# A change to a kernel

A Trainium2 kernel in Tile. Each change is traced through the code before it is run; then its result is given, and at the end why.

## The inputs

From the reference program:

~~~python
kernel_name = 'mk_sandwich_d1_jaxref_r4_72d827'
_drawn_inputs = setup_inputs
def setup_inputs(seed: int=0):
    np.random.seed(seed)
    _w = jnp.asarray
    def _L0_attn_setup():
        import jax, jax.numpy as jnp
        import numpy as np
        D_MODEL = 256
        NUM_HEADS = 16
        D_H = D_MODEL // NUM_HEADS
        BATCH, SEQ = (4, 512)
        key = jax.random.key(seed)
        kx, kq, kk, kv, ko = jax.random.split(key, 5)
        sigma = (2.0 / (D_MODEL + D_MODEL)) ** 0.5
        def trunc(k):
            return jax.random.truncated_normal(k, -3.0, 3.0, (D_MODEL, D_MODEL), dtype=jnp.float32) * sigma
        return {'x': jax.random.normal(kx, (BATCH, SEQ, D_MODEL), dtype=jnp.float32), 'Wq': trunc(kq), 'Wk': trunc(kk), 'Wv': trunc(kv), 'Wo': trunc(ko)}
    _L0_attn_in = _L0_attn_setup()
    def _L0_ffn_setup():
        import jax, jax.numpy as jnp
        import numpy as np
        ALPHA = 1.702
        LIMIT = 7.0
        TOP_K = 2
        key = jax.random.key(seed)
        ks = jax.random.split(key, 4)
        B, S, H, E, I = (2, 256, 256, 8, 512)
        return {'hidden_states': jax.random.normal(ks[0], (B, S, H), jnp.float32), 'router_weight': jax.random.normal(ks[1], (E, H), jnp.float32), 'router_bias': jnp.zeros((E,), jnp.float32), 'gate_up_proj': jax.random.normal(ks[2], (E, H, 2 * I), jnp.float32) * 0.02, 'gate_up_bias': jnp.zeros((E, 2 * I), jnp.float32), 'down_proj': jax.random.normal(ks[3], (E, I, H), jnp.float32) * 0.02, 'down_bias': jnp.zeros((E, H), jnp.float32)}
    _L0_ffn_in = _L0_ffn_setup()
    _d = {'L0_attn_x': _L0_attn_in['x'], 'L0_attn_Wq': _L0_attn_in['Wq'], 'L0_attn_Wk': _L0_attn_in['Wk'], 'L0_attn_Wv': _L0_attn_in['Wv'], 'L0_attn_Wo': _L0_attn_in['Wo'], 'L0_ffn_router_weight': _L0_ffn_in['router_weight'], 'L0_ffn_router_bias': _L0_ffn_in['router_bias'], 'L0_ffn_gate_up_proj': _L0_ffn_in['gate_up_proj'], 'L0_ffn_gate_up_bias': _L0_ffn_in['gate_up_bias'], 'L0_ffn_down_proj': _L0_ffn_in['down_proj'], 'L0_ffn_down_bias': _L0_ffn_in['down_bias']}
    _x0 = _d['L0_attn_x']
    _d['L0_attn_x'] = jax.random.normal(jax.random.fold_in(jax.random.key(seed), 1), (8, 1024, 256), dtype=_x0.dtype)
    del _x0
    return _d
def setup_inputs(seed=0):
    import zlib
    import numpy as np
    out = dict(_drawn_inputs(seed))
    spreads = {'L0_ffn_router_bias': (0.0, 0.486),
     'L0_ffn_gate_up_bias': (0.0, 0.1),
     'L0_ffn_down_bias': (0.0, 0.1)}
    factors = {}
    for name, (base, spread) in spreads.items():
        noise = np.random.default_rng([zlib.crc32(name.encode()), seed]).standard_normal(out[name].shape)
        drawn = base * np.exp(spread * noise) if base else spread * noise
        out[name] = jnp.asarray(drawn.astype(out[name].dtype))
    for name, factor in factors.items():
        out[name] = (out[name] * factor).astype(out[name].dtype)
    return out
~~~

## The kernel

This version passes the check below. Parts that the changes do not touch are left out, as marked.

~~~python
import itertools
from collections import deque
from contextlib import ExitStack
import concourse.bass as bass
import concourse.tile as tile
from concourse import mybir
from concourse.bass import ds, ts
from concourse.masks import make_identity
from concourse._compat import with_exitstack
F32 = mybir.dt.float32
AF = mybir.ActivationFunctionType
ALU = mybir.AluOpType
AX = mybir.AxisListType
PSUM = bass.MemoryType.PSUM
P = 128
EPS = 1e-5
NEG = -3.0e38
ALPHA = 1.702
LIMIT = 7.0
def piece(pe=0.0, dve=0.0, act=0.0, pool=0.0, after=0):
    return (pe, dve, act, pool), after
class Job:
    def __init__(self, gen, now):
        self.gen = gen
        self._next(now)
    def _next(self, now):
        got = next(self.gen, None)
        self.done = got is None
        if not self.done:
            self.cost, after = got
            self.ready = now + after
    def run(self, now):
        self._next(now)
def lockstep(*gens):
    live = list(gens)
    while live:
        for g in list(live):
            if next(g, "end") == "end":
                live.remove(g)
# ... lines 40 to 55 left out
):
    nc = tc.nc
    B, S, D = x.shape
    H = 16
    DH = D // H
    HS = 32
    HG = P // HS
    NG = H // HG
    VS = DH + 1
    KT = D // P
    NB = S // P
    QC = 512
    NC = S // QC
    E = router_w.shape[0]
    FF = down.shape[1]
    FT = FF // P
    TB = 512
    NT = B * S // TB
    NTB = TB // P
    I32 = mybir.dt.int32
    TOPK = 2
    TS = 256
    TN = TS // P
    R = B * S + TS
    ROWS = E * R + TS
    FULL = B * S * TOPK // TS
    HALVES = E
    NTILES = FULL + HALVES
    SURE = HALVES - 3
    EARLY = 16
    BETWEEN = [FULL - 8, FULL - 6]
    FREE = NT - 3
    SOON = NT - 1
    EACH = TB * TOPK // TS
    due_at = [min(max(EACH * (n + 1) + 5, EARLY), FULL - 1) for n in range(SOON)]
    const = ctx.enter_context(tc.tile_pool(name="const", bufs=1))
    small = ctx.enter_context(tc.tile_pool(name="small", bufs=4))
    dram = ctx.enter_context(tc.tile_pool(name="dram", bufs=1, space=bass.MemoryType.DRAM))
    x1_dram = [
        dram.tile([P, NTB, D], F32, tag=f"x1d{t}", name=f"x1d{t}") for t in range(NT)
    ]
    XD = D + 2
    xs_dram = dram.tile([ROWS, XD], F32, name="xsd")
    NOWHERE = B * S * TOPK + NTILES * (TS + 1)
    yt_dram = dram.tile([NOWHERE + TB * TOPK, D], F32, name="ytd")
    bias_dram = dram.tile([E, P, 2 * FT + D], F32, name="biasd")
    x_t = x.rearrange("b (t n p) d -> (b t) p n d", p=P, n=NTB)
    out_t = out.rearrange("b (t n p) d -> (b t) p n d", p=P, n=NTB)
    ident = const.tile([P, P], F32, name="ident")
    make_identity(nc, ident)
    nhalf_seg = const.tile([P, NTB + 1], F32, name="nhalf_seg")
    nhalf, seg_e = nhalf_seg[:, :NTB], nhalf_seg[:, NTB:]
    nc.gpsimd.memset(nhalf, -0.5)
    cmask = const.tile([P, QC], F32, name="cmask")
# ... lines 110 to 114 left out
    lower = const.tile([P, NTB, E, E], F32, name="lower")
# ... lines 116 to 120 left out
    upper = const.tile([P, NTB, E, E], F32, name="upper")
# ... lines 122 to 126 left out
    before = const.tile([P, P], F32, name="before")
# ... lines 128 to 132 left out
    ones = const.tile([P, P], F32, name="ones")
    nc.gpsimd.memset(ones, 1.0)
    region = const.tile([P, NTB, E], F32, name="region")
# ... lines 136 to 139 left out
    zeros = const.tile([P, TN, XD], F32, name="zeros")
# ... lines 141 to 145 left out
    place = const.tile([P, NTB], F32, name="place")
# ... lines 147 to 150 left out
    wT = {
        name: const.tile([P, KT, D], F32, name=f"w{name}T") for name in ("q", "k", "v", "o")
    }
    rw32 = const.tile([P, KT, HS], F32, name="rw32")
    nc.gpsimd.memset(rw32, 0.0)
    rbias = const.tile([P, NTB, E], F32, name="rbias")
    slots = const.tile([P, NT, TOPK, NTB], I32, name="slots")
    chosen_w = const.tile([P, NT, TOPK, NTB], F32, name="chosen_w")
    counts = const.tile([P, NT + 1, E], F32, name="counts")
    nc.gpsimd.memset(counts, 0.0)
    routed = []
    mixed = const.tile([P, NT + 2], I32, name="mixed")
# ... lines 163 to 166 left out
    itile = const.tile([P, NTILES], F32, name="itile")
    def count_up(ramp):
        nc.gpsimd.iota(
            ramp, pattern=[[1, NTILES]], base=0, channel_multiplier=0,
            allow_small_or_imprecise_dtypes=True,
        )
# ... lines 173 to 178 left out
    xp = ctx.enter_context(tc.tile_pool(name="xload", bufs=3))
    XS = TN * XD
    IN_X = NB * D // (TN * D)
    def x_buffer(name):
        return xp.tile([P, IN_X * XS], F32, tag="x", name=name)
    def load_x(b):
        xt = x_buffer(f"x_{b}")[:, : NB * D].rearrange("p (n d) -> p n d", n=NB)
        for t in range(NB // NTB):
            nc.sync.dma_start(out=xt[:, ts(t, NTB), :], in_=x_t[b * (NB // NTB) + t])
        return xt
# ... lines 189 to 191 left out
    def in_order(put, scatter=False):
        if free[0]:
            return
        for before_it in fixed if scatter else fixed + loose:
            tc.add_manual_dep(
                put.ins, before_it,
                mybir.DependencyInfo(mybir.DependencyClass.NoSync, mybir.DependencyReason.DATA),
                reason="order of the source",
            )
        if scatter:
            loose.append(put.ins.name)
        else:
            fixed[:], loose[:] = [put.ins.name], []
    def apart(put, group):
        tc.declare_no_dep(put.ins, group=group, reason="scatters to different rows")
        tc.add_to_no_dep_group(group, put.ins)
    def ahead_of(load, group):
        tc.add_to_no_dep_group(group, load.ins)
    def loaded(ap, most, engine=mybir.EngineType.SP):
        return nc.values_load(
            ap, engines=[engine], min_val=0, max_val=most,
            skip_runtime_bounds_check_because="tables made on the chip from counts of tokens",
        )
    def slot_rows(at, n=TN):
        return xs_dram[ds(at, n * P), :].rearrange("(n p) d -> p n d", p=P)
    def blocks(i):
        return TN if i < FULL else 1
    def fill_tails():
        tail = small.tile([P, E], F32, tag="tail", name="tail")
        nc.vector.tensor_tensor(tail, counts[:, NT, :], region[:, 0, :], ALU.add)
        itail = small.tile([P, E], I32, tag="itail", name="itail")
        nc.vector.tensor_copy(itail, tail)
        for e in range(E):
            at = loaded(itail[0:1, e : e + 1], E * R)
            apart(nc.sync.dma_start(out=slot_rows(at), in_=zeros), "xs")
    LATE = 4
    tables = {
        n: const.tile([1, 2, NTILES], I32, name=f"table{n}") for n in (NT - LATE, NT)
    }
    regions = {
        n: const.tile([P, NTILES], F32, name=f"regions{n}") for n in (NT - LATE, NT)
    }
    known = set()
    taken = const.tile([P, E], F32, name="taken")
    of_e = const.tile([P, E], F32, name="of_e")
    nc.vector.tensor_scalar(of_e, region[:, 0, :], 1.0 / R, seg_e, ALU.mult, ALU.is_equal)
    def table(nr):
        yield piece(dve=0.8)
        first_ones = nr < NT
        log = TS.bit_length() - 1
        ni = tp.tile([P, NT + 1, E], I32, tag="ni", name=f"ni_{nr}")
        fi = tp.tile([P, E], I32, tag="fi", name=f"fi_{nr}")
# ... lines 244 to 248 left out
        else:
            spare = tp.tile([P, KT, QC], F32, tag="aT0", name=f"spare_{nr}")
# ... lines 251 to 265 left out
        yield piece(dve=0.6)
        nf = tp.tile([P, NT + 1, E], F32, tag="nf", name=f"nf_{nr}")
        nc.vector.tensor_copy(nf, ni)
        yield piece(dve=0.7)
# ... lines 270 to 286 left out
        new = tp.tile([P, NT, E], F32, tag="new", name=f"new_{nr}")
        nc.vector.tensor_tensor(new, nf[:, 1:, :], nf[:, :NT, :], ALU.subtract)
        if first_ones:
            nc.vector.memset(new[:, nr:, :], 0.0)
        yield piece(pe=0.6, dve=0.2, after=3 if first_ones else 5)
        ps = ps_b.tile([P, 3], F32, tag="b", name=f"segps_{nr}")
        if first_ones:
            odd = new
        for k, v in enumerate((new, odd, nf[:, :NT, :])):
            nc.tensor.matmul(
                ps[:, k : k + 1], lhsT=v.rearrange("p r e -> p (r e)"), rhs=ident[:, 0:1],
                start=True, stop=True,
            )
        seg = tp.tile([P, 3], F32, tag="seg", name=f"seg_{nr}")
        nc.vector.tensor_copy(seg, ps)
        yield piece(pe=0.3, dve=0.9, after=2)
        ps = ps_b.tile([P, 3], F32, tag="b", name=f"firstps_{nr}")
        nc.tensor.matmul(ps[:, 0:2], lhsT=before, rhs=seg[:, 0:2], start=True, stop=True)
        if not first_ones:
            nc.tensor.matmul(ps[:, 2:3], lhsT=ones, rhs=seg[:, 0:1], start=True, stop=True)
        ends = tp.tile([P, 2], F32, tag="ends", name=f"ends_{nr}")
        nc.vector.tensor_scalar(
# ... lines 309 to 311 left out
        if not first_ones:
            alone = spare[:, 1, 4 * NTILES : 4 * NTILES + 2]
            nc.vector.tensor_scalar(
                alone[:, 0:1], ps[:, 2:3], float(FULL - EARLY), float(TN), ALU.max, ALU.mult
            )
            nc.vector.tensor_scalar(
# ... lines 318 to 320 left out
        at = tp.tile([P, 1], F32, tag="at", name=f"at_{nr}")
# ... lines 322 to 326 left out
        yield piece(dve=1.0)
        mine = tp.tile([P, NTILES], F32, tag="mine", name=f"mine_{nr}")
# ... lines 329 to 332 left out
        two = tp.tile([P, 2, NTILES], F32, tag="two", name=f"two_{nr}")
# ... lines 334 to 345 left out
        nc.vector.tensor_scalar(two[:, 0, :], mine, seg_e, None, ALU.mult)
        yield piece(pe=0.5, dve=0.6, after=2 if first_ones else 5)
        ps = ps_b.tile([P, 2, NTILES], F32, tag="b", name=f"tabps_{nr}")
        nc.tensor.matmul(
            ps.rearrange("o k i -> o (k i)"), lhsT=ones,
            rhs=two.rearrange("p k i -> p (k i)"), start=True, stop=True,
        )
        nc.vector.tensor_copy(tables[nr][:, 0, :], ps[0:1, 0, :])
# ... lines 354 to 357 left out
        if first_ones:
            yield piece(dve=0.9)
            some = tp.tile([P, 1], F32, tag="some", name=f"some_{nr}")
            nc.vector.tensor_scalar(
                some, ends[:, 0:1], -1.0, float(EARLY), ALU.mult, ALU.add
            )
            nc.vector.tensor_scalar(some, some, 0.0, seg[:, 0:1], ALU.max, ALU.min)
            each = tp.tile([P, E], F32, tag="each", name=f"each_{nr}")
            nc.vector.tensor_scalar(each, of_e, some, None, ALU.mult)
            yield piece(pe=0.3, dve=0.2, after=1)
            ps = ps_b.tile([P, E], F32, tag="b", name=f"takenps_{nr}")
            nc.tensor.matmul(ps, lhsT=ones, rhs=each, start=True, stop=True)
            nc.vector.tensor_copy(taken, ps)
        known.add(nr)
        if not first_ones:
# ... lines 373 to 376 left out
            nc.gpsimd.iota(
                limits, pattern=[[EACH, SOON]], base=EACH + 5,
                channel_multiplier=0, allow_small_or_imprecise_dtypes=True,
            )
            nc.vector.tensor_reduce(met, nf[0:1, 1 : SOON + 1, :], AX.X, ALU.add)
            nc.vector.tensor_scalar(
                limits, limits, float(EARLY), float(FULL - 1), ALU.max, ALU.min
            )
            nc.vector.tensor_tensor(met, limits, met, ALU.is_ge)
            all_met = spare[0:1, 1, 4 * NTILES + 4 : 4 * NTILES + 8]
            nc.vector.tensor_reduce(all_met[:, 0:1], met, AX.X, ALU.min)
            nc.vector.tensor_reduce(
                all_met[:, 1:2], over[0:1, : FREE + 1].rearrange("p r e -> p (r e)"),
                AX.X, ALU.max,
            )
            yield piece(dve=0.9)
            sums = spare[0:1, 1, 4 * NTILES + 8 : 4 * NTILES + 12]
            nc.vector.tensor_reduce(sums[:, 0:1], odd[0:1, NT - 2, :], AX.X, ALU.add)
            nc.vector.tensor_reduce(sums[:, 1:2], most[0:1], AX.X, ALU.add)
            nc.vector.tensor_scalar(
                sums[:, 1:2], sums[:, 1:2], float(FULL), float(TN), ALU.max, ALU.mult
            )
            nc.vector.tensor_tensor(sums[:, 1:2], sums[:, 1:2], sums[:, 0:1], ALU.add)
            nc.vector.tensor_scalar(
                sums[:, 2:3], sums[:, 1:2], float(TN * FULL + len(BETWEEN)) + 0.5, None,
                ALU.is_lt,
            )
            nc.vector.tensor_scalar(
                sums[:, 3:4], sums[:, 0:1], 0.5, sums[:, 2:3], ALU.is_lt, ALU.max
            )
            nc.vector.tensor_tensor(
# ... lines 408 to 423 left out
            nc.gpsimd.iota(
                come, pattern=[[TB * TOPK, NT]], base=-NOWHERE, channel_multiplier=0,
                allow_small_or_imprecise_dtypes=True,
            )
            nc.vector.tensor_scalar(
                come_from, come, all_met[:, 3:4], float(NOWHERE), ALU.mult, ALU.add
            )
    def ln_steps(src, nb):
        st = small.tile([P, NTB, 6], F32, tag="st", name="st")
        mv = small.tile([P, NTB, 2], F32, tag="mv", name="mv")
# ... lines 434 to 437 left out
        yield piece(dve=0.2)
        ve = small.tile([P, NTB], F32, tag="ve", name="ve")
# ... lines 440 to 442 left out
        yield piece(pool=1.1, after=1)
        rstd = small.tile([P, NTB], F32, tag="rstd", name="rstd")
        in_order(nc.gpsimd.tensor_tensor(rstd[:, :nb], ve[:, :nb], nhalf[:, :nb], ALU.pow))
        return mv, rstd
    def ln_stats(src, nb):
        steps = ln_steps(src, nb)
        while True:
            try:
                next(steps)
            except StopIteration as end:
                return end.value
    def ln_apply(dst, src, mv, rstd, n, engine=None):
        put = (engine or nc.vector).tensor_scalar(
            dst, src, mv[:, n, 0:1], rstd[:, n : n + 1], ALU.subtract, ALU.mult
        )
        if engine is nc.gpsimd:
            in_order(put)
    tp = ctx.enter_context(tc.tile_pool(name="tables", bufs=1))
    ap2 = ctx.enter_context(tc.tile_pool(name="attn2", bufs=2))
    ps_b = ctx.enter_context(tc.tile_pool(name="ps_b", bufs=3, space=PSUM))
    with ExitStack() as attn:
        ap0 = attn.enter_context(tc.tile_pool(name="attn0", bufs=1))
        ap1 = attn.enter_context(tc.tile_pool(name="attn1", bufs=1))
        ap3 = attn.enter_context(tc.tile_pool(name="attn3", bufs=2))
        ptp = attn.enter_context(tc.tile_pool(name="pt", bufs=3))
        ps_a = attn.enter_context(tc.tile_pool(name="ps_a", bufs=2, space=PSUM))
        ps_v = attn.enter_context(tc.tile_pool(name="ps_v", bufs=1, space=PSUM))
        NU = 3
        vps, qPs, kPs = [], [], []
        uns, xnTs = {}, {}
        for i in range(2):
            vps.append(ap1.tile([P, NB, H * VS + HS - VS], F32, name=f"vpad{i}"))
        for i in range(NU):
            qPs.append(ap1.tile([P, S], F32, name=f"qP{i}"))
            kPs.append(ap1.tile([P, S], F32, name=f"kP{i}"))
        mxs = [ap1.tile([P, HG, NB, 3], F32, name=f"mx{i}") for i in range(2)]
        def fill(i):
            in_order(nc.gpsimd.memset(qPs[i], 0.0))
            in_order(nc.gpsimd.memset(kPs[i], 1.0))
        def turn_x(b, t, xn, kt):
            ps = ps_b.tile([P, NTB, P], F32, tag="b", name=f"xps_{b}_{t}_{kt}")
            for n in range(NTB):
                nc.tensor.transpose(ps[:, n, :], xn[:, n, ts(kt, P)], ident)
            nc.scalar.copy(xnTs[b][:, kt, ts(t, TB)], ps.rearrange("p n c -> p (n c)"))
        def weights(name, wr, kt):
            ps = ps_b.tile([P, KT, P], F32, tag="b", name=f"wps_{name}_{kt}")
            for ot in range(KT):
                nc.tensor.transpose(ps[:, ot, :], wr[:, ot, ts(kt, P)], ident)
            nc.scalar.activation(
                wT[name][:, kt, :], ps.rearrange("p t o -> p (t o)"), AF.Copy,
                scale=DH**-0.5 if name == "q" else 1.0,
            )
        def begin():
# ... lines 496 to 499 left out
            ):
                wr[name] = ap2.tile([P, KT, D], F32, tag=tag, name=f"wr_{name}")
                queue.dma_start(out=wr[name], in_=w.rearrange("(t p) i -> p t i", p=P))
            wr["r"] = ap2.tile([E, D], F32, tag="xT", name="rwr")
            nc.scalar.dma_start(out=wr["r"], in_=router_w)
            wr["gub"] = ap2.tile([E * 2 * FT, P], F32, tag="xT", name="gubr")
# ... lines 506 to 511 left out
            xnTs[0] = ap0.tile([P, KT, S], F32, tag="xnT", name="xnT_0")
            steps = [ln_steps(xt[:, ts(t, NTB), :], NTB) for t in range(NC)]
            def all_of(gen):
                while True:
                    try:
                        next(gen)
                    except StopIteration as end:
                        return end.value
            def apply(t, mv, rstd):
                shift = small.tile([P, NTB], F32, tag="shift", name="shift")
# ... lines 522 to 525 left out
                xn = ap3.tile([P, NTB, D], F32, tag="xn", name=f"xn_0_{t}")
# ... lines 527 to 536 left out
            for name in ("q", "k"):
                uns[0, 0, name] = ap0.tile(
# ... lines 539 to 550 left out
            for kt in range(KT):
                turn_x(0, 0, xn, kt)
            xn = apply(1, *got)
            for t in range(NC):
                if t:
                    for kt in range(KT):
                        turn_x(0, t, xn, kt)
                for name in ("q", "k"):
                    project_chunk(0, 0, name, t)
                spread(0, ts(t, QC))
            for mx in mxs:
                in_order(nc.gpsimd.memset(mx, NEG))
            for vp in vps:
                in_order(nc.gpsimd.memset(vp, 1.0))
            for i in range(1, NU):
                fill(i)
            return wr
        def others(wr):
            rwr, gubr = wr["r"], wr["gub"]
            nc.sync.dma_start(
                out=xs_dram[ds(E * R, TS), :].rearrange("(n p) d -> p n d", p=P), in_=zeros
            )
            nc.sync.dma_start(
                out=yt_dram[ds(NOWHERE, TB * TOPK), :].rearrange("(n p) d -> p n d", p=P),
                in_=zeros[:, 0:1, :D].to_broadcast([P, NTB * TOPK, D]),
            )
            for name in ("v", "o"):
                for kt in range(KT):
                    yield piece(pe=0.3, act=0.45)
                    weights(name, wr[name], kt)
            yield piece(pe=0.3, dve=0.2)
            ps = ps_b.tile([P, KT, E], F32, tag="b", name="rps")
            for kt in range(KT):
                nc.tensor.transpose(ps[:, kt, :], rwr[:, ts(kt, P)], ident[:E, :E])
            nc.vector.tensor_copy(rw32[:, :, :E], ps)
            yield piece(pe=0.2, dve=0.4)
            ps = ps_b.tile([P, E * 2 * FT], F32, tag="b", name="gubps")
            nc.tensor.transpose(ps, gubr, ident[: E * 2 * FT, : E * 2 * FT])
            bias = ap2.tile([P, E, 2 * FT], F32, tag="lgT", name="bias")
            nc.vector.tensor_copy(bias, ps.rearrange("p (e c) -> p e c", e=E))
# ... lines 591 to 598 left out
        def prep(b):
            xt = xs[b]
            xnT = ap0.tile([P, KT, S], F32, tag="xnT", name=f"xnT_{b}")
            xnTs[b] = xnT
            for t in range(NB // NTB):
                mv, rstd = yield from ln_steps(xt[:, ts(t, NTB), :], NTB)
                xn = ap3.tile([P, NTB, D], F32, tag="xn", name=f"xn_{b}_{t}")
                for n in range(NTB):
                    yield piece(pool=1.25)
                    ln_apply(xn[:, n, :], xt[:, t * NTB + n, :], mv, rstd, n, nc.gpsimd)
                for kt in range(KT):
                    yield piece(pe=0.5, act=0.6, after=0 if kt else 2)
                    turn_x(b, t, xn, kt)
        def values(b):
            xnT = xnTs[b]
            for n2 in range(NB // 2):
                yield piece(pe=1.75, act=0.6, after=0 if n2 else 1)
                ps = ps_b.tile([P, 2, D], F32, tag="b", name=f"vps_{b}_{n2}")
                for k in range(2):
                    for kt in range(KT):
                        nc.tensor.matmul(
                            ps[:, k, :], lhsT=xnT[:, kt, ts(2 * n2 + k, P)], rhs=wT["v"][:, kt, :],
                            start=(kt == 0), stop=(kt == KT - 1),
                        )
                nc.scalar.copy(
                    vps[b % 2][:, ts(n2, 2), : H * VS].rearrange(
                        "p n (h c) -> p n h c", c=VS
                    )[:, :, :, :DH],
                    ps.rearrange("p n (h d) -> p n h d", d=DH),
                )
        def project_chunk(b, g2, name, c):
            ps = ps_b.tile([P, QC], F32, tag="b", name=f"pj{name}_{b}_{g2}_{c}")
            for kt in range(KT):
                nc.tensor.matmul(
                    ps, lhsT=wT[name][:, kt, ts(g2, P)], rhs=xnTs[b][:, kt, ts(c, QC)],
                    start=(kt == 0), stop=(kt == KT - 1),
                )
            nc.scalar.copy(uns[b, g2, name][:, ts(c, QC)], ps)
        def project(b, g2):
            for name in ("q", "k"):
                uns[b, g2, name] = ap0.tile(
                    [P, S], F32, tag=f"un{name}{g2}", name=f"un{name}_{b}_{g2}"
                )
                for c in range(NC):
                    yield piece(pe=1.75, act=0.6, after=0 if c else 1)
                    project_chunk(b, g2, name, c)
        def spread(u, cols=slice(0, S)):
            b, g = divmod(u, NG)
            row = qPs[u % NU].rearrange("(h r) (a n s) -> h r a n s", r=HS, n=TN, s=D)
            for a in range(S // (TN * D) if u >= NU else 0):
                nc.sync.dma_start(out=row[:, DH, a], in_=zeros[:HG, :, :D])
            for name, dsts in (("q", qPs), ("k", kPs)):
                for hh in range(HG):
                    nc.sync.dma_start(
                        out=dsts[u % NU][ds(hh * HS, DH), cols],
                        in_=uns[b, g // 2, name][ds((g % 2 * HG + hh) * DH, DH), cols],
                    )
        n = QC // P
        assert n == 4 and NC == 2
        WHOLE, EDGE, TWO = range(3)
        STEPS = []
        for c in range(NC):
            i0 = c * n
            if c:
                STEPS.append((
                    TWO, [(1, 0, 2 * P), (n + 1, 1, 2 * P)], [(0, 2, 2 * P), (1, n + 2, 2 * P)]
                ))
            STEPS.append((EDGE, [(i0 + 3, c, QC)], [(c, i0, 0)]))
            STEPS.append((
                TWO, [(i0, c, P), (i0 + 2, c, 3 * P)], [(c, i0 + 1, P), (c, i0 + 3, 3 * P)]
            ))
        STEPS += [(WHOLE, [(n + i, 0, QC)], [(1, i, 0)]) for i in range(n)]
        K = len(STEPS)
        def maxima_tiles(u):
            b, g = divmod(u, NG)
            qP, kP = qPs[u % NU], kPs[u % NU]
            mx = mxs[u % 2]
            edges = {}
            def rows(c):
                yield piece(dve=0.2)
                nm = ap2.tile([P, HG, n], F32, tag="nm", name=f"nm_{u}_{c}")
                nc.vector.tensor_reduce(nm, mx[:, :, ts(c, n), :], AX.X, ALU.max, negate=True)
                yield piece(pe=0.15, act=0.3, after=1 if u else 4)
                ps = ps_b.tile([HG * n, P], F32, tag="b", name=f"nmps_{u}_{c}")
                nc.tensor.transpose(ps, nm.rearrange("p h i -> p (h i)"), ident)
                nmT = ap2.tile([HG * n, P], F32, tag="nmT", name=f"nmT_{u}_{c}")
                nc.scalar.copy(nmT, ps)
                for hh in range(HG):
                    nc.sync.dma_start(
                        out=qP[hh * HS + DH : hh * HS + DH + 1, ts(c, QC)].rearrange(
                            "o (i q) -> o i q", q=P
                        ),
                        in_=nmT[ts(hh, n), :],
                    )
            left = [
                sum(c in {i // n for i, _, _ in tiles} for _, tiles, _ in STEPS)
                for c in range(NC)
            ]
            def of_two(k):
                (i, _, w), (i2, _, _) = STEPS[k][1]
                return slice(i, i2 + 1, i2 - i), w == P
            def pair_of_heads(k, pair):
                kind, tiles, _ = STEPS[k]
                ps = ps_a.tile([P, 2, QC], F32, tag="a", name=f"sa_{u}_{k}_{pair}")
                def scores(hh, part):
                    if part == len(tiles):
                        return
                    i, c, w = tiles[part]
                    at = sum(t[2] for t in tiles[:part])
                    r = ds((2 * pair + hh) * HS, HS)
                    nc.tensor.matmul(
                        ps[:, hh, ds(at, w)], lhsT=qP[r, ts(i, P)], rhs=kP[r, ds(c * QC, w)],
                        start=True, stop=True,
                    )
                def reduce():
                    heads = ts(pair, 2)
                    i, c, w = tiles[0]
                    if kind == EDGE:
                        for hh in range(2):
                            nc.vector.tensor_tensor_reduce(
                                out=ps[:, hh, :], in0=ps[:, hh, :], in1=cmask,
                                scale=1.0, scalar=NEG, op0=ALU.add, op1=ALU.max,
                                accum_out=mx[:, 2 * pair + hh, i, 0:1],
                            )
                    elif kind == WHOLE:
                        nc.vector.tensor_reduce(mx[:, heads, i, 2:3], ps, AX.X, ALU.max)
                    else:
                        both, short = of_two(k)
                        if k not in edges:
                            edges[k] = ap2.tile(
                                [P, HG, 2, P], F32, tag="edge", name=f"edge_{u}_{k}"
                            )
                        blocks = ps.rearrange("p h (b k) -> p h b k", k=P)
                        if short:
                            nc.vector.tensor_reduce(
                                mx[:, heads, tiles[1][0], 0:1], ps[:, :, P : 3 * P],
                                AX.X, ALU.max,
                            )
                            at = blocks[:, :, 0:4:3, :]
                        else:
                            nc.vector.tensor_reduce(
                                mx[:, heads, both, 0], blocks[:, :, 0:4:2, :], AX.X, ALU.max
                            )
                            at = blocks[:, :, 1:4:2, :]
                        nc.scalar.copy(edges[k][:, heads], at)
                return scores, reduce
            def counted_off(k):
                for c in {i // n for i, _, _ in STEPS[k][1]}:
                    left[c] -= 1
                    if not left[c]:
                        rows_of[u, c] = start(urgent, rows(c))
            def masked_edges(k):
                d = edges.pop(k)
                yield piece(pool=1.25)
                in_order(nc.gpsimd.affine_select(
                    out=d, in_=d, compare_op=ALU.is_ge, fill=NEG,
                    base=0, pattern=[[0, HG], [0, 2], [-1, P]], channel_multiplier=1,
                ))
                yield piece(dve=1.2, after=1)
                nc.vector.tensor_reduce(mx[:, :, of_two(k)[0], 1], d, AX.X, ALU.max)
                counted_off(k)
            def done(k):
                if k in edges:
                    start(urgent, masked_edges(k))
                else:
                    counted_off(k)
            return pair_of_heads, done
        def values_tiles(u):
            b, g = divmod(u, NG)
            qP, kP, vp = qPs[u % NU], kPs[u % NU], vps[b % 2]
            state, avs_of, begun = {}, {}, set()
            def parts(k):
                at = 0
                for c, j, off in STEPS[k][2]:
                    yield c, j, off, at
                    at += QC - off
            def pair_of_heads(k, pair):
                if k not in state:
                    state[k] = ptp.tile([P, HG, QC], F32, tag="pT", name=f"pT_{u}_{k}")
                pT = state[k]
                if u == B * NG - 1 and pair:
                    both = ps_a.tile([P, 2, QC], F32, tag="a", name=f"sb_{u}_{k}_{pair}")
                    banks = [both[:, hh, :] for hh in range(2)]
                else:
                    banks = [
                        ps_b.tile([P, QC], F32, tag="b", name=f"sb_{u}_{k}_{2 * pair + hh}")
                        for hh in range(2)
                    ]
                def scores(hh, part):
                    if part == len(STEPS[k][2]):
                        return
                    c, j, off, at = list(parts(k))[part]
                    r = ds((2 * pair + hh) * HS, HS)
                    nc.tensor.matmul(
                        banks[hh][:, ds(at, QC - off)], lhsT=kP[r, ts(j, P)],
                        rhs=qP[r, ds(c * QC + off, QC - off)],
                        start=True, stop=True,
                    )
                def exps():
                    if u == B * NG - 1 and pair:
                        nc.scalar.activation(pT[:, ts(pair, 2), :], both, AF.Exp)
                        return
                    for hh in range(2):
                        nc.scalar.activation(pT[:, 2 * pair + hh, :], banks[hh], AF.Exp)
                return scores, exps
            def masked(k):
                if STEPS[k][0] == WHOLE:
                    return
                for c, j, off, at in parts(k):
                    d = state[k][:, :, ds(at, P)]
                    in_order(nc.gpsimd.affine_select(
                        out=d, in_=d, compare_op=ALU.is_ge, fill=0.0,
                        base=0, pattern=[[0, HG], [1, P]], channel_multiplier=-1,
                    ))
            def weighted(k, half):
                pT = state[k]
                lo, hi = half * QC // 2, (half + 1) * QC // 2
                for c, j, off, at in parts(k):
                    a, z = max(lo, at), min(hi, at + QC - off)
                    if a >= z:
                        continue
                    if c not in begun:
                        avs_of[c] = ps_v.tile([P, QC], F32, tag="v", name=f"av_{u}_{c}")
                    av = avs_of[c]
                    last = z == at + QC - off and not any(
                        c == t[0] for step in STEPS[k + 1 :] for t in step[2]
                    )
                    for hh in range(HG):
                        nc.tensor.matmul(
                            av[ds(hh * HS, HS), ds(off + a - at, z - a)],
                            lhsT=vp[:, j, ds((g * HG + hh) * VS, HS)],
                            rhs=pT[:, hh, a:z],
                            start=c not in begun, stop=last,
                        )
                    begun.add(c)
                    if last:
                        avs = ap2.tile([P, QC], F32, tag="avs", name=f"avs_{u}_{c}")
                        nc.vector.transpose(avs, av)
                        credit[1] -= 0.65
                        start(urgent, normalize(u, c, avs))
                if half == 1:
                    del state[k]
            return pair_of_heads, masked, weighted
        aTs, finishes, turned_x = {}, [], set()
        def normalize(u, c, avs):
            b, g = divmod(u, NG)
            if (b, c) not in aTs:
                pool, tag = (ap2, "aT") if b % 2 else (tp, f"aT{c}")
                aTs[b, c] = pool.tile([P, KT, QC], F32, tag=tag, name=f"aT_{b}_{c}")
            yield piece(dve=0.6)
            ph = avs.rearrange("p (s r) -> p s r", r=HS)
            rec = ap2.tile([P, QC // HS], F32, tag="rec", name=f"rec_{u}_{c}")
            nc.vector.reciprocal(rec, ph[:, :, DH])
            nc.vector.tensor_tensor(
                ph[:, :, :DH], ph[:, :, :DH],
                rec.unsqueeze(2).to_broadcast([P, QC // HS, DH]), ALU.mult,
            )
            yield piece(dve=0.65)
            avn = ap2.tile([P, QC], F32, tag="avs", name=f"avn_{u}_{c}")
            nc.vector.transpose(avn, avs)
            yield piece(after=1)
            for hh in range(HG):
                nc.sync.dma_start(
                    out=aTs[b, c][ds((g % 2 * HG + hh) * DH, DH), g // 2, :],
                    in_=avn[ds(hh * HS, DH), :],
                )
            if g == NG - 1:
                finishes.append(start(back, finish(b, c)))
        def finish(b, c):
# ... lines 868 to 870 left out
            while nth > 1 and nth - 2 not in turned_x:
                yield piece(after=1)
            copy = nc.vector.tensor_copy if last and c == 0 else nc.scalar.copy
            y = ap2.tile([P, NTB, D], F32, tag="y", name=f"y_{b}_{c}")
            for n2 in range(NTB // 2):
                yield piece(pe=1.75, act=0.6, after=0 if n2 else 2)
                ps = ps_b.tile([P, 2, D], F32, tag="b", name=f"yps_{b}_{c}_{n2}")
                for k in range(2):
                    for kt in range(KT):
                        nc.tensor.matmul(
                            ps[:, k, :], lhsT=aT[:, kt, ts(n2 * 2 + k, P)], rhs=wT["o"][:, kt, :],
                            start=(kt == 0), stop=(kt == KT - 1),
                        )
                copy(y[:, ts(n2, 2), :], ps)
            yield piece(after=1)
            if last:
# ... lines 887 to 889 left out
            for n in range(NTB):
# ... lines 891 to 894 left out
                else:
                    yield piece(pool=1.25)
                    ln_apply(y[:, n, :], y[:, n, :], mv, rstd, n, nc.gpsimd)
                    yield piece(pool=0.75)
                    in_order(nc.gpsimd.tensor_tensor(*add))
            yield piece(after=2)
            nc.sync.dma_start(out=x1_dram[b * NC + c], in_=y)
# ... lines 902 to 904 left out
        def normed(dst, src):
            mv, rstd = yield from ln_steps(src, NTB)
            yield piece(dve=0.2, after=2)
            shift = small.tile([P, NTB], F32, tag="shift", name="shift")
# ... lines 909 to 912 left out
            for n in range(NTB):
                yield piece(act=0.55, after=0 if n else 1)
                nc.scalar.activation(
                    dst[:, n, :D], src[:, n, :], AF.Identity,
# ... lines 917 to 919 left out
        def route(t, x1, last):
            xn = ap2.tile([P, NTB, XD], F32, tag="xn2", name=f"xn2_{t}")
# ... lines 922 to 930 left out
            xT = ap2.tile([P, KT, TB], F32, tag="xT", name=f"xT_{t}")
            for kt in range(KT):
                yield piece(pe=0.5, act=0.6, after=0 if kt else 2)
                ps = ps_b.tile([P, NTB, P], F32, tag="b", name=f"x2ps_{t}_{kt}")
                for n in range(NTB):
                    nc.tensor.transpose(ps[:, n, :], xn[:, n, ts(kt, P)], ident)
                nc.scalar.copy(xT[:, kt, :], ps.rearrange("p n c -> p (n c)"))
            yield piece(pe=0.6, act=0.3, after=1 + 2 * more)
            ps = ps_b.tile([P, P], F32, tag="b", name=f"lpsT_{t}")
            for kt in range(KT):
                for n in range(NTB):
                    nc.tensor.matmul(
                        ps[ds(n * HS, HS), :], lhsT=rw32[:, kt, :], rhs=xT[:, kt, ts(n, P)],
                        start=(kt == 0), stop=(kt == KT - 1),
                    )
            lgT = ap2.tile([P, P], F32, tag="lgT", name=f"lgT_{t}")
            nc.scalar.copy(lgT, ps)
            yield piece(pe=0.2, dve=0.2, after=1 + more)
            lps = ps_b.tile([P, NTB, HS], F32, tag="b", name=f"lps_{t}")
            nc.tensor.transpose(lps.rearrange("p n r -> p (n r)"), lgT, ident)
            lg = ap2.tile([P, NTB, E], F32, tag="lg", name=f"lg_{t}")
            nc.vector.tensor_tensor(lg, lps[:, :, :E], rbias, ALU.add)
            yield piece(dve=0.4)
            mx = small.tile([P, NTB], F32, tag="lmx", name="lmx")
            nc.vector.tensor_reduce(mx, lg, AX.X, ALU.max)
            nc.vector.tensor_tensor(
                lg, lg, mx.unsqueeze(2).to_broadcast([P, NTB, E]), ALU.subtract
            )
            yield piece(act=0.25, after=1)
            sc = ap2.tile([P, NTB, E], F32, tag="sc", name=f"sc_{t}")
            nc.scalar.activation(
                sc.rearrange("p n e -> p (n e)"), lg.rearrange("p n e -> p (n e)"), AF.Exp
            )
            yield piece(dve=0.6, after=1)
            sm = small.tile([P, NTB], F32, tag="lsm", name="lsm")
            nc.vector.tensor_reduce(sm, sc, AX.X, ALU.add)
            nc.vector.reciprocal(sm, sm)
            nc.vector.tensor_tensor(
# ... lines 969 to 971 left out
            rank = ap2.tile([P, NTB, E], F32, tag="rank", name=f"rank_{t}")
            s_j = sc.unsqueeze(2).to_broadcast([P, NTB, E, E])
            s_e = sc.unsqueeze(3).to_broadcast([P, NTB, E, E])
            gt = ap2.tile([P, NTB, E, E], F32, tag="gt", name=f"gt_{t}")
            ge = ap2.tile([P, NTB, E, E], F32, tag="ge", name=f"ge_{t}")
# ... lines 977 to 982 left out
            nc.vector.tensor_tensor(ge, ge, gt, ALU.add)
            nc.vector.tensor_reduce(rank, ge, AX.X, ALU.add)
            yield piece(dve=0.5)
            is_r = ap2.tile([P, TOPK, NTB, E], F32, tag="is_r", name=f"is_r_{t}")
            chosen = ap2.tile([P, NTB, E], F32, tag="chosen", name=f"chosen_{t}")
            for r in range(TOPK):
                nc.vector.tensor_scalar(is_r[:, r], rank, float(r), None, ALU.is_equal)
            nc.vector.tensor_scalar(chosen, rank, float(TOPK), None, ALU.is_lt)
            yield piece(pe=0.6, dve=0.2, after=1 + 4 * more)
            cps = ps_b.tile([P, 2, NTB, E], F32, tag="b", name=f"cps_{t}")
            for k, m in enumerate((before, ones)):
# ... lines 994 to 997 left out
            counted = ap2.tile([P, 2, NTB, E], F32, tag="counted", name=f"counted_{t}")
            nc.vector.tensor_copy(counted, cps)
            yield piece(dve=1.5)
            slot = ap2.tile([P, NTB, E], F32, tag="slot", name=f"slot_{t}")
# ... lines 1002 to 1005 left out
            for n in range(NTB):
                nc.vector.tensor_tensor(slot[:, n, :], slot[:, n, :], so_far, ALU.add)
                after = counts[:, nth + 1, :]
                if n + 1 < NTB:
                    after = small.tile([P, E], F32, tag="after", name="after")
                nc.vector.tensor_tensor(after, so_far, counted[:, 1, n, :], ALU.add)
                so_far = after
            for of, dst in ((slot, slots), (sc, chosen_w)):
                yield piece(dve=0.6)
                pick = ap2.tile([P, TOPK, NTB, E], F32, tag="pick", name=f"pick_{t}")
# ... lines 1016 to 1018 left out
                if dst is slots:
                    sf = ap2.tile([P, TOPK, NTB], F32, tag="sf", name=f"sf_{t}")
# ... lines 1021 to 1028 left out
            first_of = ap2.tile([P, NTB, E], F32, tag="rank", name=f"first_{t}")
# ... lines 1030 to 1050 left out
        def start(kind, gen):
            job = Job(gen, now)
            kind.append(job)
            return job
        def emit(kind, job):
            job.run(now)
            if job.done:
                kind.remove(job)
        def candidates():
            for kind in (urgent, due[:1], back):
                for job in list(kind):
                    yield (due if kind is not urgent and kind is not back else kind), job
        def earn(*us):
            for i, more in enumerate(us):
                credit[i] = min(credit[i] + more, 1.3 if i == 3 else 0.9)
        def affordable(least, most):
            for kind, job in candidates():
                if job.ready <= now and least <= job.cost[0] <= most and all(
                    not cost or has >= 0 or (kind is urgent and not i)
                    for i, (cost, has) in enumerate(zip(job.cost, credit))
                ):
                    return kind, job
        def spend(least=0.0, most=9.0):
            found = affordable(least, most)
            if found:
                kind, job = found
                found = job.cost
                for i, cost in enumerate(job.cost):
                    credit[i] -= cost
                emit(kind, job)
            return found
        def pump(*us, most=9.0):
            nonlocal now
            earn(*us)
            while True:
                got = spend(most=most)
                if not got:
                    break
                if got[0] >= 0.3 and most <= 1.0:
                    most = min(most, 0.29)
            now += 1
        def finish_by(*jobs):
            while not all(job.done for job in jobs):
                emit(due, due[0])
        def finish_all():
            while urgent or due or back:
                for kind, job in candidates():
                    emit(kind, job)
        early = {}
        def load_early():
            flat = x_buffer("early")
            for i in range(IN_X):
                early[i] = flat[:, ts(i, XS)].rearrange("p (n d) -> p n d", n=TN)
                at = loaded(tables[NT - LATE][:, 1, i : i + 1], E * R)
                ahead_of(nc.sync.dma_start(out=early[i], in_=slot_rows(at)), "xs")
        DELAY = 2
# ... lines 1107 to 1205 left out
    def pool(name, bufs, **where):
        return ctx.enter_context(
            tc.tile_pool(name=name, bufs=bufs, reuse_waits="tile", **where)
        )
# ... lines 1210 to 1215 left out
    def load_tile(i):
# ... lines 1217 to 1219 left out
        if xs_sb is None:
            at = loaded(tab[:, 1, i : i + 1], E * R)
            xs_sb = m4.tile([P, TN, XD], F32, tag="xs", name=f"xs_{i}")
# ... lines 1223 to 1226 left out
        wg = m3.tile([P, KT, 2 * FF], F32, tag="wg", name=f"wg_{i}")
# ... lines 1228 to 1230 left out
        bs = m4.tile([P, 2 * FT + D], F32, tag="bs", name=f"bs_{i}")
# ... lines 1232 to 1234 left out
        wd = m4.tile([P, FT, D], F32, tag="wd", name=f"wd_{i}")
# ... lines 1236 to 1239 left out
    places = m1.tile([P, NTILES, TN], I32, name="places")
    def turned(i, xs_sb):
        ps = ps_x.tile([P, KT, TS], F32, tag="x", name=f"xtps_{i}")
# ... lines 1243 to 1246 left out
        xT = m2.tile([P, KT, TS], F32, tag="xsT", name=f"xsT_{i}")[:, :, : nb * P]
        nc.scalar.copy(xT, ps[:, :, : nb * P])
        far = m4.tile([P, TN], F32, tag="far", name=f"far_{i}")[:, :nb]
# ... lines 1250 to 1259 left out
    def quarter(i, f, xT, wg, bs, act):
        w = blocks(i) * P
        ps = ps_gu.tile([P, 2, TS], F32, tag="gu", name=f"gu_{i}_{f}")
        for half in range(2):
# ... lines 1264 to 1272 left out
        gt = m3.tile([P, TS], F32, tag="gate", name=f"gate_{i}_{f}")[:, :w]
        nc.vector.tensor_scalar(gt, ps[:, 0, :w], bs[:, f : f + 1], LIMIT, ALU.add, ALU.min)
        sg = m3.tile([P, TS], F32, tag="sig", name=f"sig_{i}_{f}")[:, :w]
        nc.scalar.activation(sg, gt, AF.Sigmoid, scale=ALPHA)
        up = m3.tile([P, TS], F32, tag="up", name=f"up_{i}_{f}")[:, :w]
# ... lines 1278 to 1283 left out
        def product():
            nc.vector.scalar_tensor_tensor(
                act[:, f, :w], up, 1.0 - LIMIT, sg, ALU.max, ALU.mult
            )
        return product
    def lower_half(i, act, wd, bs, final=False):
        nb = blocks(i)
        y = m4.tile([P, TN, D], F32, tag="ys", name=f"ys_{i}")
        if final:
            pss = [
                ps_gu.tile([P, 1, D], F32, tag="gu", name=f"dn_{i}_{n}") for n in range(TN)
            ]
        else:
            ps = ps_b.tile([P, TN, D], F32, tag="b", name=f"dn_{i}")
# ... lines 1298 to 1322 left out
    def both(r, final=False, own=None):
        t = routed[r]
        def like(pool, tag, name):
            return (own or pool).tile([P, NTB, D], F32, tag=tag, name=f"{name}_{t}")
        x1 = like(ap2, "y", "x1")
        nc.sync.dma_start(out=x1, in_=x1_dram[t])
        if own:
            yy = own.tile([P, NTB * TOPK * D], F32, tag="yy", name=f"yy_{t}")
# ... lines 1331 to 1333 left out
        def results(at):
            return yt_dram[ds(at, TB * TOPK), :].rearrange(
                "(p n r) d -> p n r d", p=P, n=NTB
            )
        of = results(t * TB * TOPK)
# ... lines 1339 to 1342 left out
            def load(rows):
                ahead_of(nc.sync.dma_start(out=yy, in_=rows), "yt")
# ... lines 1345 to 1352 left out
        st = small.tile([P, NTB, 6], F32, tag="st", name="st")
        mv = small.tile([P, NTB, 2], F32, tag="mv", name="mv")
        ve = small.tile([P, NTB], F32, tag="ve", name="ve")
        rstd = small.tile([P, NTB], F32, tag="rstd", name="rstd")
        shift = small.tile([P, NTB], F32, tag="shift", name="shift")
# ... lines 1358 to 1399 left out
    def tile_alone(i):
        xs_sb, wg, bs, wd = load_tile(i)
        xT = turned(i, xs_sb)
        act = m2.tile([P, FT, TS], F32, tag="act", name=f"act_{i}")
# ... lines 1404 to 1410 left out
        for _ in lower_half(i, act, wd, bs):
            pass
    AHEAD = 2
    engines = mybir.EngineType
    with tc.manual_schedule(engines={engines.PE, engines.DVE, engines.Activation}):
        free[0] = False
        loads = {0: load_tile(0)}
        for i in range(IN_X, 2 * IN_X):
            at = loaded(tables[NT - LATE][:, 1, i : i + 1], E * R)
            early[i] = m4.tile([P, TN, XD], F32, tag="xs", name=f"xs_{i}")
# ... lines 1421 to 1428 left out
        def an_end(i):
            if ends and i >= ends[0][0]:
                stepped.add(ends[0][1])
                if next(ends[0][1], "end") == "end":
                    ends.popleft()
# ... lines 1434 to 1441 left out
        for nth, i in enumerate(order):
# ... lines 1443 to 1449 left out
            act = m2.tile([P, FT, TS], F32, tag="act", name=f"act_{i}")
# ... lines 1451 to 1476 left out
            ):
                waiting.append(ready)
                ready += 1
            if waiting and len(ends) < 2:
                work = both(waiting.popleft())
                next(work)
                wait = 2 if full < FULL - 3 else 1.5 if full < FULL - 1 else 1.625
# ... lines 1484 to 1486 left out
        for _ in behind:
# ... lines 1488 to 1509 left out
_INS = [
# ... lines 1511 to 1514 left out
_OUTS = [((8, 1024, 256), "float32")]
def kernel(**inputs):
# ... lines 1517 to 1523 left out
    for name in _INS:
        a = _np.ascontiguousarray(inputs[name])
        arrays[f"in_{name}_dram"] = a
        args.append(
            nc.dram_tensor(
# ... lines 1529 to 1531 left out
    for i, (shape, dtype) in enumerate(_OUTS):
        dt = _mybir.dt.from_np(_np.dtype(dtype))
        args.append(nc.dram_tensor(f"out_{i}_dram", shape, dt, kind="ExternalOutput").ap())
# ... lines 1535 to 1540 left out
~~~

## The check

Each version is built for the chip and then run in the instruction-level simulator with its race detector on. The run must end, and the outputs must be finite and agree with the reference within bounds. A version can fail by a data race, a semaphore race, a deadlock, NaN or inf, wrong values, a read of memory that it has not written, or a refusal by the build. The simulator fills memory that was never written with NaN and refuses most reads of bytes that still belong to an earlier tile. Tile gives a tile its slot at its first write; tiles of one tag take their slots in the order in which the code first writes them, while other ready work may be reordered; a deadlock over slots is found when the kernel is built. The race detector takes semaphore waits and drains, with what follows from them, as order. Queue order serves between TensorE's matmuls and transposes, except in the row-tile case below; on another engine it does not order a compute instruction's write after an earlier compute instruction's read, whatever the distance. It also counts as data races, when nothing orders them, two engines on one PSUM bank and 32-partition quadrant, reads included; two matmuls from different row tiles of one tiling mode into one bank and quadrant; and two Pool instructions in which different Q7 cores both read or both write the same 16 partitions, the cores being counted from each operand's start partition. A wait on an engine's compute instruction covers its earlier compute instructions. Most reads of SBUF or PSUM bytes last written under another tensor's name are refused, padding included.

## Change 1, to the kernel above

~~~diff
--- before.py
+++ after.py
@@ -776,30 +776,32 @@
                 if k not in state:
                     state[k] = ptp.tile([P, HG, QC], F32, tag="pT", name=f"pT_{u}_{k}")
                 pT = state[k]
+                HC = QC // 2
                 if u == B * NG - 1 and pair:
                     both = ps_a.tile([P, 2, QC], F32, tag="a", name=f"sb_{u}_{k}_{pair}")
-                    banks = [both[:, hh, :] for hh in range(2)]
+                    banks = [both[:, half, :] for half in range(2)]
                 else:
                     banks = [
-                        ps_b.tile([P, QC], F32, tag="b", name=f"sb_{u}_{k}_{2 * pair + hh}")
-                        for hh in range(2)
+                        ps_b.tile([P, QC], F32, tag="b", name=f"sb_{u}_{k}_{2 * pair + half}")
+                        for half in range(2)
                     ]
-                def scores(hh, part):
-                    if part == len(STEPS[k][2]):
-                        return
-                    c, j, off, at = list(parts(k))[part]
+                def scores(hh, half):
                     r = ds((2 * pair + hh) * HS, HS)
-                    nc.tensor.matmul(
-                        banks[hh][:, ds(at, QC - off)], lhsT=kP[r, ts(j, P)],
-                        rhs=qP[r, ds(c * QC + off, QC - off)],
-                        start=True, stop=True,
-                    )
+                    for c, j, off, at in parts(k):
+                        a, z = max(half * HC, at), min((half + 1) * HC, at + QC - off)
+                        if a < z:
+                            nc.tensor.matmul(
+                                banks[half][:, ds(hh * HC + a - half * HC, z - a)],
+                                lhsT=kP[r, ts(j, P)],
+                                rhs=qP[r, ds(c * QC + off + a - at, z - a)],
+                                start=True, stop=True,
+                            )
                 def exps():
-                    if u == B * NG - 1 and pair:
-                        nc.scalar.activation(pT[:, ts(pair, 2), :], both, AF.Exp)
-                        return
-                    for hh in range(2):
-                        nc.scalar.activation(pT[:, 2 * pair + hh, :], banks[hh], AF.Exp)
+                    for half in range(2):
+                        nc.scalar.activation(
+                            pT[:, ts(pair, 2), ts(half, HC)],
+                            banks[half].rearrange("p (h q) -> p h q", h=2), AF.Exp,
+                        )
                 return scores, exps
             def masked(k):
                 if STEPS[k][0] == WHOLE:
~~~

### Trace

1. The diff, hunk by hunk, all inside `values_tiles(u).pair_of_heads`:
- `HC = QC // 2` is added: 256 columns.
- `both` (tag `"a"`, pool `ps_a`) keeps its shape `[P, 2, QC]`; its second index is renamed from head to column half.
- The two `ps_b` tiles (tag `"b"`, `[P, QC]`) keep count, shape and tag; only names and meaning change, from head to half.
- `scores(hh, part)` becomes `scores(hh, half)`: it walks all `parts(k)`, clips each to the half, and writes `banks[half]` at column `hh * HC + a - half * HC`.
- `exps` becomes two activations, one per half, from `banks[half]` viewed as `[P, 2, HC]` into `pT[:, ts(pair, 2), ts(half, HC)]`. The single wide activation for the last unit goes.

2. Tags and space. Two `ps_b` tiles per call, as before, each 512 fp32 = 2 KiB, one bank. `both` is two banks, as before. No pool grows, and the first write of both `"b"` tiles still comes from the scores of the same call. Slot order can shift only if half 1 were written first; `half` takes the place of `part`.

3. Which values does the caller pass for the second argument? The call sites are in the left-out lines 1107 to 1205. The old body returned at `part == len(STEPS[k][2])`, and `STEPS` has one or two entries there, so the argument covers 0 and 1: a one-part step returned at 1, a two-part step used both. The new body needs exactly 0 and 1. Nothing printed contradicts that.

4. Column arithmetic, first TWO step with c=0: `[(0, 1, P), (0, 3, 3 * P)]`. `parts` gives (c=0, j=1, off=128, at=0), width 384, and (c=0, j=3, off=384, at=384), width 128.
- half 0: first part a=0, z=256, destination `hh*256 + 0`, width 256, rhs from 0+128+0=128. Second part a=384, z=256, skipped.
- half 1: first part a=256, z=384, destination `hh*256`, width 128, rhs from 128+256=384. Second part a=384, z=512, destination `hh*256+128`, width 128, rhs 384+384-384=384.
Every one of the 512 columns of each head is written once, with the query columns that the old form used.

5. The other kinds. EDGE c=0: (0, 0, 0), at=0, width 512, giving 0..256 and 256..512. The middle TWO: `[(0, 2, 2 * P), (1, 6, 2 * P)]`, widths 256 and 256, one per half; for c=1, rhs starts at 512+256+256-256=768 and ends at 1024, inside S=1024. WHOLE last, (1, 7, 0): rhs 512..768 and 768..1024. All in bounds.

6. Does `exps` read only what was written, into the right place? Bank `half` holds head 0 in columns 0..255 and head 1 in 256..511. `rearrange("p (h q) -> p h q", h=2)` gives [128, 2, 256]. The destination `pT[:, 2*pair:2*pair+2, half*256:(half+1)*256]` is also [128, 2, 256]. `masked` and `weighted` read `state[k]` with the old layout, which is unchanged. ScalarE may read PSUM and write SBUF. Values and shapes agree.

7. Accumulate bits: can `start=True` of one head harm the other head's half of the bank? The Trainium skill's PSUM page says that the first matmul of a group clears bits over the whole bank in the quadrants written, not data. Every matmul here is its own group with `start=True, stop=True`; none adds to an earlier one. Column ranges are disjoint. No sum is lost through the bits.

8. Which row tiles now write one bank? The lines are `r = ds((2 * pair + hh) * HS, HS)`, `lhsT=kP[r, ts(j, P)]`, `rhs=qP[r, ...]`, with HS=32. For pair 0: hh=0 uses partitions 0..31, row tile 0; hh=1 uses 32..63, row tile 32. For pair 1: row tiles 64 and 96. `lhsT` has 128 columns, so each output covers partitions 0..127, all four quadrants.
Before the change the destination was `banks[hh]`: row tile 0 owned one bank and row tile 32 the other, so two row tiles never met in a bank.
Now it is `banks[half]`. WHOLE step, k=K-1, pair 0, half 0: scores(0, 0) writes bank 0 columns 0..255 from row tile 0; scores(1, 0) writes bank 0 columns 256..511 from row tile 32. Same bank, same four quadrants, same tiling mode (32 rows by 128 columns).

9. Does anything order those two? Both are TensorE instructions. Queue order covers TensorE pairs except across row tiles, which is exactly this pair. Tile's own tracking gives two TensorE instructions queue order only, and asks that each row tile have its own PSUM tile. The Trainium skill's PSUM page states that different row tiles cannot access one bank at the same time, that software must synchronise them, and that such writes raise the collision error, with wrong sums for small widths. Disjoint columns do not help: the conflict goes by bank and quadrant, and the hardware does not arbitrate.

10. Could an unrelated wait stand between the two? Such a wait would have to rest on an instruction that itself follows the completion of head 0's matmul. The first reader of the bank is `exps`, which needs both heads of a half, so it cannot come between them in either half 0 or half 1. A reader of only one head's columns no longer exists. The caller's order of `hh` and `half` is left out, but in either nesting the two heads write each bank before its activation. Other work placed between by the unseen caller could in principle carry a wait, but no printed line makes one that covers head 0's scores in every one of the many steps.

11. The last unit, `u == B * NG - 1 and pair`: `both[:, half, :]` is one bank per half, again shared by row tiles 64 and 96. Same conflict.

12. Remaining places: `maxima_tiles` still writes `ps[:, hh, :]`, a bank per head, so it is untouched. `weighted` contracts over all 128 partitions, one row tile, into separate column quadrants; untouched. ScalarE reads of `banks[half]` follow the matmuls through Tile's semaphores.

13. Weighing. Arithmetic, coverage, slots and the activation all agree with the old results, so a value fault is not indicated. The sharing of each score bank by two row tiles occurs in the first unit and in every step, with nothing printed to order the pair, and is counted as a data race. The forecast is a race report on the score matmuls in PSUM.

Verdict before the run: it fails with a data race (chance of passing: 4 in 100).

### Result

The version failed with a data race.

~~~text
PsumBankConflict: PSUM bank conflict (core 0): PE WRITE(sb_0_0_2_548) and the earlier PE WRITE(sb_0_0_2_548) both use PSUM bank 0, partitions 0-31, and nothing orders them: the earlier instruction is PE instruction #119 and engine PE is only synchronized with PE instructions through #112. PSUM collision: two Tensor Engine matmuls from different row tiles (stationary operands at SBUF partitions 64 and 96, tiling mode 32x128) write the same PSUM bank quadrant (partitions 0-127 and 0-127) without ordering. The PE array runs different row tiles of one tiling mode concurrently; on trn2 this is NRT error 1004 (PSUM_COLLISION) at 4 or more fp32 columns per matmul and silently wrong sums at 1-2 columns.
Prior Instruction I-552 :  PE Matmult wait:S[Activation_49]>=35 out=[dt.float32@sb_0_0_2_548_set:[[512, 128], [1, 256]]] in=[dt.float32@qP0_172_set+65536:[[1024, 32], [1, 256]], dt.float32@kP0_173_set+65536:[[1024, 32], [1, 128]]] start_tensor_calc=True stop_tensor_calc=True tile_size=(32, 128) tile_position=(64, 0)  update:S[PE_49]++1
Current Instruction I-553 :  PE Matmult wait:S[DMAHW4_49]>=112 out=[dt.float32@sb_0_0_2_548_set+256:[[512, 128], [1, 256]]] in=[dt.float32@qP0_172_set+98304:[[1024, 32], [1, 256]], dt.float32@kP0_173_set+98304:[[1024, 32], [1, 128]]] start_tensor_calc=True stop_tensor_calc=True tile_size=(32, 128) tile_position=(96, 0)  update:S[PE_49]++1
~~~

## Why change 1 failed

Another version passed the same check. Against the failing version (the hunks that bear on the fault; 3 others are left out):

~~~diff
--- before.py
+++ after.py
@@ -776,32 +779,30 @@
                 if k not in state:
                     state[k] = ptp.tile([P, HG, QC], F32, tag="pT", name=f"pT_{u}_{k}")
                 pT = state[k]
-                HC = QC // 2
                 if u == B * NG - 1 and pair:
                     both = ps_a.tile([P, 2, QC], F32, tag="a", name=f"sb_{u}_{k}_{pair}")
-                    banks = [both[:, half, :] for half in range(2)]
+                    banks = [both[:, hh, :] for hh in range(2)]
                 else:
                     banks = [
-                        ps_b.tile([P, QC], F32, tag="b", name=f"sb_{u}_{k}_{2 * pair + half}")
-                        for half in range(2)
+                        ps_b.tile([P, QC], F32, tag="b", name=f"sb_{u}_{k}_{2 * pair + hh}")
+                        for hh in range(2)
                     ]
-                def scores(hh, half):
+                def scores(hh, part):
+                    if part == len(STEPS[k][2]):
+                        return
+                    c, j, off, at = list(parts(k))[part]
                     r = ds((2 * pair + hh) * HS, HS)
-                    for c, j, off, at in parts(k):
-                        a, z = max(half * HC, at), min((half + 1) * HC, at + QC - off)
-                        if a < z:
-                            nc.tensor.matmul(
-                                banks[half][:, ds(hh * HC + a - half * HC, z - a)],
-                                lhsT=kP[r, ts(j, P)],
-                                rhs=qP[r, ds(c * QC + off + a - at, z - a)],
-                                start=True, stop=True,
-                            )
+                    nc.tensor.matmul(
+                        banks[hh][:, ds(at, QC - off)], lhsT=kP[r, ts(j, P)],
+                        rhs=qP[r, ds(c * QC + off, QC - off)],
+                        start=True, stop=True,
+                    )
                 def exps():
-                    for half in range(2):
-                        nc.scalar.activation(
-                            pT[:, ts(pair, 2), ts(half, HC)],
-                            banks[half].rearrange("p (h q) -> p h q", h=2), AF.Exp,
-                        )
+                    if u == B * NG - 1 and pair:
+                        nc.scalar.activation(pT[:, ts(pair, 2), :], both, AF.Exp)
+                        return
+                    for hh in range(2):
+                        nc.scalar.activation(pT[:, 2 * pair + hh, :], banks[hh], AF.Exp)
                 return scores, exps
             def masked(k):
                 if STEPS[k][0] == WHOLE:
~~~

The new `scores` writes `banks[half][:, ds(hh * HC + a - half * HC, z - a)]`, so both heads of a pair write one PSUM bank, 256 columns each. Their operands come from `r = ds((2 * pair + hh) * HS, HS)`. For pair 1 these are partitions 64 and 96, two row tiles of the 32x128 mode, and each output covers all 128 partitions.

The message shows this on `sb_0_0_2`, which is unit 0, step 0, pair 1, half 0. I-552 (tile position 64) writes columns 0 to 255 and I-553 (tile position 96) writes from column 256. I-553 waits on `DMAHW4_49`, yet PE is synchronized with itself only through #112, short of #119. Both heads stay in the bank until `exps` reads it, so no reader separates them.

The rule is in the message and in the Trainium skill's PSUM page: row tiles of one mode may not write one bank and quadrant at once, disjoint columns or not, and queue order does not serve across them.

The repair returns to `banks[hh][:, ds(at, QC - off)]`, a bank per head, and to `exps` by head. That cures the fault: two row tiles no longer share a score bank. A chip would be harmed too: the page gives error 1004 at four or more columns, and the reported writes have 256 (not run).

The trace in hindsight. The forecast was right. Step 8 decided it, with step 9 supplying the rule.

One false step: step 5 says "WHOLE last, (1, 7, 0)". The entry `[(1, i, 0)] for i in range(n)` ends at (1, 3, 0); 7 belongs to the other list, `(n + i, 0, QC)`. The rhs ranges 512..768 and 768..1024 stand.

Step 8 worked pair 0 at the last step; the report names pair 1 at step 0, row tiles 64 and 96. Whether pair 0 also collides is not shown.

Step 3 inferred the caller's arguments from left-out lines, and step 10 left an unseen ordering wait open. The result settles step 10 for this pair: none covered #119. Step 11's conflict in `both` is not run; the passing version restores a bank per head there too.

When a change regroups matmul outputs in PSUM, list for each bank and quadrant the start partitions of the operands that write it; two row tiles of one tiling mode there need a wait or an explicit drain between them, even on disjoint columns.
